# A change to a kernel

A Trainium2 kernel in raw Bass. Each change is traced through the code before it is run; then its result is given, and at the end why.

## The inputs

From the reference program:

~~~python
kernel_name = 'mk_adj_resnorm_d1_adj_r2_8797a3'
_drawn_inputs = setup_inputs
def setup_inputs(seed: int=0):
    np.random.seed(seed)
    _w = jnp.asarray
    def _rec_inputs():
        import jax
        import jax.numpy as jnp
        _gk = jax.random.key(seed)
        x = -0.0002928 + 1 * jax.random.normal(jax.random.fold_in(_gk, 1), (8, 1024, 128), jnp.float32)
        _w = (1.0 + jnp.arange(1024, dtype=jnp.float32)) ** (-0.5)
        _w = _w / _w.mean()
        _pij = jnp.clip(0.0078125 * _w[:, None] * _w[None, :], 0.0, 1.0)
        _a = jax.random.uniform(jax.random.fold_in(_gk, 2), (8, 1024, 1024)) < _pij
        _af = _a.astype(jnp.float32)
        adj = _af
        _nm = jnp.ones((8, 1024), dtype=bool)
        nodemask = jnp.where(_nm, 1.0, 0.0).astype(jnp.float32)
        return (x, adj, nodemask)
    x, adj, nodemask = _rec_inputs()
    def _L0_gnn_setup():
        import jax, jax.numpy as jnp
        import numpy as np
        B, N, C, L = (32, 512, 128, 4)
        def _gru_cell(m, h, w_ih, w_hh, b_ih, b_hh):
            gx = m @ w_ih.T + b_ih
            gh = h @ w_hh.T + b_hh
            xr, xz, xn = jnp.split(gx, 3, axis=-1)
            hr, hz, hn = jnp.split(gh, 3, axis=-1)
            r = jax.nn.sigmoid(xr + hr)
            z = jax.nn.sigmoid(xz + hz)
            n = jnp.tanh(xn + r * hn)
            return (1.0 - z) * n + z * h
        key = jax.random.key(seed)
        ks = jax.random.split(key, 8)
        x = jax.random.normal(ks[0], (B, N, C), dtype=jnp.float32)
        adj = jax.random.randint(ks[1], (B, N, N), 0, 2).astype(jnp.float32)
        mask = jnp.ones((B, N), dtype=jnp.float32)
        s = 1.0 / np.sqrt(C)
        weight = jax.random.uniform(ks[2], (L, C, C), minval=-s, maxval=s, dtype=jnp.float32)
        w_ih = jax.random.uniform(ks[3], (L, 3 * C, C), minval=-s, maxval=s, dtype=jnp.float32)
        w_hh = jax.random.uniform(ks[4], (L, 3 * C, C), minval=-s, maxval=s, dtype=jnp.float32)
        b_ih = jax.random.uniform(ks[5], (L, 3 * C), minval=-s, maxval=s, dtype=jnp.float32)
        b_hh = jax.random.uniform(ks[6], (L, 3 * C), minval=-s, maxval=s, dtype=jnp.float32)
        return {'x': x, 'adj': adj, 'mask': mask, 'weight': weight, 'w_ih': w_ih, 'w_hh': w_hh, 'b_ih': b_ih, 'b_hh': b_hh}
    _L0_gnn_all = _L0_gnn_setup()
    _L0_gnn_in = {k: v for k, v in _L0_gnn_all.items() if k in ('weight', 'w_ih', 'w_hh', 'b_ih', 'b_hh')}
    del _L0_gnn_all
    return {'x': x, 'adj': adj, 'nodemask': nodemask, 'L0_gnn_weight': _L0_gnn_in['weight'], 'L0_gnn_w_ih': _L0_gnn_in['w_ih'], 'L0_gnn_w_hh': _L0_gnn_in['w_hh'], 'L0_gnn_b_ih': _L0_gnn_in['b_ih'], 'L0_gnn_b_hh': _L0_gnn_in['b_hh']}
def setup_inputs(seed=0):
    import zlib
    import numpy as np
    out = dict(_drawn_inputs(seed))
    spreads = {}
    factors = {}
    for name, (base, spread) in spreads.items():
        noise = np.random.default_rng([zlib.crc32(name.encode()), seed]).standard_normal(out[name].shape)
        drawn = base * np.exp(spread * noise) if base else spread * noise
        out[name] = jnp.asarray(drawn.astype(out[name].dtype))
    for name, factor in factors.items():
        out[name] = (out[name] * factor).astype(out[name].dtype)
    return out
~~~

## The kernel

This version passes the check below. Parts that the changes do not touch are left out, as marked.

~~~python
from contextlib import ExitStack
import concourse.bass as bass
from concourse import mybir
F32 = mybir.dt.float32
F32R = mybir.dt.float32r
I32 = mybir.dt.int32
U16 = mybir.dt.uint16
BF16 = mybir.dt.bfloat16
ALU = mybir.AluOpType
ACT = mybir.ActivationFunctionType
AX = mybir.AxisListType
P = 128
EPS = 1e-5
def gnn_kernel(nc, x, adj, nodemask, weight, w_ih, w_hh, b_ih, b_hh, out):
    B, N, C = x.shape
    L = weight.shape[0]
    NB = N // P
    H = N // 2
    HB = NB // 2
    G = 3
    PAIRS = B // 2
    STEPS = 2 * L
    HS = 2 * STEPS
    HS_IN = HS - 4
    ctx = ExitStack()
    with ctx:
        def sb(name, shape, dt=F32):
            return ctx.enter_context(nc.sbuf_tensor(name, shape, dt))
        def sem(name):
            return ctx.enter_context(nc.semaphore(name))
# ... lines 31 to 35 left out
        nat_lo = sb("nat_lo", [P, 2, NB, C], F32R)
        hT = sb("hT", [P, 2, N])
        hT_hi = sb("hT_hi", [P, 2, N], F32R)
        hT_lo = sb("hT_lo", [P, 2, N], F32R)
        S_hi = sb("S_hi", [P, 2, H], F32R)
        S_lo = sb("S_lo", [P, 2, H], F32R)
        work = sb("work", [P, 4, 2, H])
        r_sb, z_sb, t_sb, n_sb = (work[:, i] for i in range(4))
        wx_hi = sb("wx_hi", [P, L, G * C], F32R)
        wx_lo = sb("wx_lo", [P, L, G * C], F32R)
        wh_hi = sb("wh_hi", [P, L, G * C], F32R)
        wh_lo = sb("wh_lo", [P, L, G * C], F32R)
        ident = sb("ident", [P, P])
        ones = sb("ones", [P, 1])
        act_scratch = sb("act_scratch", [P, 1])
        bias = sb("bias", [P, 2, L * G])
        bsum = sb("bsum", [P, L * G])
        mask = sb("mask", [P, B * NB])
        low = sb("low", [P, N], I32)
        lowf = sb("lowf", [P, 1])
        low_sums = sb("low_sums", [P, B * NB])
        low_words = sb("low_words", [P, N], BF16)
        flag = sb("flag", [P, 1], I32)
        stats = sb("stats", [P, NB, 6])
        mv = sb("mv", [P, 2, NB, 2])
        vare = sb("vare", [P, 2, NB])
        mhalf = sb("mhalf", [P, NB])
        rstd = sb("rstd", [P, 2, NB])
        shift = sb("shift", [P, 2, NB])
        p_S = [ctx.enter_context(nc.psum_tensor(f"p_S{h}", [P, H], F32)) for h in range(2)]
        p_r = ctx.enter_context(nc.psum_tensor("p_r", [P, H], F32))
        p_z = ctx.enter_context(nc.psum_tensor("p_z", [P, H], F32))
        p_hn = ctx.enter_context(nc.psum_tensor("p_hn", [P, H], F32))
        p_xn = ctx.enter_context(nc.psum_tensor("p_xn", [P, H], F32))
        p_tr = [ctx.enter_context(nc.psum_tensor(f"p_tr{h}", [P, HB, P], F32)) for h in range(2)]
        p_start = [(p_r, p_z), (p_hn, p_xn), (p_r, p_z), (p_hn, p_xn)]
        p_rows = p_start[L - 1][1][:, G * C:]
        Q = P // 32
        bounce = nc.dram_tensor("bounce", [2, P, H], F32, kind="Internal").ap()
        turned = work[:, 0]
        back = low[:, :].bitcast(F32).rearrange("p (h q j c) -> p h q j c", h=2, q=Q, j=HB)
        def natural(t, s, h):
            return t[:, s, h * HB:(h + 1) * HB].rearrange("p j (q c) -> p q j c", q=Q)
        def flat(t):
            return t[:, :, :].rearrange("p a b -> p (a b)")
        places_start = [work[:, 0:2].rearrange("p a b c -> p (a b c)")[:, 0:N], hT[:, 1],
                        y[:, 0].rearrange("p a b -> p (a b)"), y[:, 1].rearrange("p a b -> p (a b)")]
        w_nat = [t[:, 0:(1 + 2 * G) * C].rearrange("p (q d) -> p q d", d=C) for t in places_start]
        w_tr = work[:, 2:4].rearrange("p a b c -> p (a b c)")[:, 0:L * (1 + G) * C].rearrange("p (l d) -> p l d", l=L)
        bias_rows, mask_rows = (t[:, N - P:N] for t in places_start[0:2])
        ident_zero = sem("ident_zero")
        ident_made = sem("ident_made")
        rows_in = sem("rows_in")
        w_in = [sem(f"w_in{l}") for l in range(L)]
        start_tr = sem("start_tr")
        start_copied = sem("start_copied")
        start_joined = sem("start_joined")
        start_hi = sem("start_hi")
        start_lo = sem("start_lo")
        rows_out = sem("rows_out")
        adj_loaded = [sem(f"adj_loaded{j}") for j in range(NB)]
        adj_ready = sem("adj_ready")
        adj_checked = sem("adj_checked")
        odd_ready = sem("odd_ready")
        ones_made = sem("ones_made")
        x_loaded = [sem(f"x_loaded{s}") for s in range(2)]
        y_loaded = [sem(f"y_loaded{s}") for s in range(2)]
        out_stored = [sem(f"out_stored{s}") for s in range(2)]
        xnat_hi = sem("xnat_hi")
        xnat_lo = sem("xnat_lo")
        x_tr = sem("x_tr")
        xT_hi = sem("xT_hi")
        xT_done = sem("xT_done")
        xT_whole = sem("xT_whole")
        s_done = sem("s_done")
# ... lines 111 to 164 left out
        CHAIN = 5
# ... lines 166 to 169 left out
        def pairs(eng, body):
            body(0, True, False)
            with eng.Fori(1, PAIRS - 1) as p:
                body(p, False, False)
            body(PAIRS - 1, False, True)
        def general(eng, body, stores=False):
            eng.wait_ge(flag_made, 1)
            inexact = eng.value_load(flag[0:1, 0:1], min_val=0, max_val=1)
            if stores:
                eng.wait_ge(out_stored[0], 16 * PAIRS)
                eng.wait_ge(out_stored[1], 16 * (PAIRS + 2))
            with eng.If(inexact != 0):
                with eng.Fori(0, B) as b:
                    body(b)
                if stores:
                    eng.wait_ge(out_stored[1], 16 * (PAIRS + 2 + B))
        def half(h):
            return slice(h * H, (h + 1) * H)
        def quarter(n):
            return slice(n * H // 2, (n + 1) * H // 2)
        LAST_BLOCKS = (slice(0, HB), slice(HB, HB + HB // 2), slice(HB + HB // 2, NB))
        def wait_adj(eng, graph, j, shared=False):
            if not shared:
                eng.wait_ge(adj_ready, NB * graph + j + 1)
            elif j % 2:
                eng.wait_ge(odd_ready, HB * graph + j // 2 + 1)
            else:
                eng.wait_ge(adj_ready, NB * graph + j + 2)
        def by_gate(t):
            return t.rearrange("c (p q) -> c q p", q=G)
        def by_block(t):
            return t.rearrange("c (q p) -> c q p", q=G)
        def store_last(eng, n):
            eng.wait_ge(y_normed, B - 1 + n)
            eng.dma_start(out_v[B - 1][:, LAST_BLOCKS[n]], y[:, 1, LAST_BLOCKS[n]]).then_inc(out_stored[1], 16)
        block = ctx.enter_context(nc.Block())
        @block.sync
        def _(sp):
            def load_layer(l):
                sp.dma_start(w_nat[l][:, 0], weight[l]).then_inc(w_in[l], 16)
                sp.dma_start(w_nat[l][:, 1:1 + G], w_ih[l].rearrange("(p q) d -> p q d", p=P)).then_inc(w_in[l], 16)
                sp.dma_start(w_nat[l][:, 1 + G:], w_hh[l].rearrange("(p q) d -> p q d", p=P)).then_inc(w_in[l], 16)
            def load_rows():
                sp.dma_start(bias_rows[0:L * G], b_ih.rearrange("l (q p) -> (l q) p", p=P)).then_inc(rows_in, 16)
                sp.dma_start(bias_rows[L * G:2 * L * G], b_hh.rearrange("l (q p) -> (l q) p", p=P)).then_inc(rows_in, 16)
                sp.dma_start(mask_rows[0:B * NB], nodemask.rearrange("b (j p) -> (b j) p", p=P)).then_inc(rows_in, 16)
# ... lines 216 to 226 left out
            def next_adj(p, s, first, last, blocks):
                for j in blocks:
                    if s == 0:
                        sp.wait_ge(adj_checked, NB * (2 * p) + j + 1)
                        if first:
                            wait_adj(sp, 1, j, True)
                    else:
                        wait_adj(sp, 2 * p + 2, j)
                    sp.dma_start(adj_in[:, j], adj_v[0 if last else 2 * p + 2 + s, j]).then_inc(adj_loaded[j], 16)
            def store(p, s):
                sp.wait_ge(y_normed, 2 * p + s + 1)
                sp.dma_start(out_v[2 * p + s], y[:, s]).then_inc(out_stored[s], 16)
            def load_y(p, s, first):
                if not first:
                    sp.wait_ge(out_stored[s], 16 * p)
                sp.dma_start(y[:, s], x_v[2 * p + s]).then_inc(y_loaded[s], 16)
            def send_back(p, g, first):
                for h in range(2):
# ... lines 245 to 253 left out
                    elif g == STEPS - 1:
                        sp.wait_ge(y_added, 4 * p + h + 1)
                    else:
                        sp.wait_ge(nat_split, HS_IN * p + 2 * (g - 1) + h + 1)
                    sp.wait_ge(bounce_out[h], 16 * (STEPS * p + g + 1))
                    sp.dma_start(back[:, h].rearrange("p q j c -> p q (j c)"),
                                 bounce[h].rearrange("(q r) (m f) -> (r m) q f", q=Q, m=Q)).then_inc(bounce_back[h], 16)
            def body(p, first, last):
                for g in range(STEPS):
# ... lines 263 to 268 left out
                    elif g == 4:
                        if first:
                            sp.wait_ge(start_tr, L)
                        else:
                            store(p - 1, 0)
                    elif g == 5:
# ... lines 275 to 279 left out
                    if last:
                        pass
                    elif g == 5:
                        for s in range(2):
                            sp.wait_ge(xnat_lo, 2 * p + s + 1)
                            sp.dma_start(x_in[:, s], x_v[2 * p + 2 + s]).then_inc(x_loaded[s], 16)
                    elif g == STEPS - 2:
                        next_adj(p, 1, first, False, range(0, 2))
                    elif g == STEPS - 1:
                        next_adj(p, 1, first, False, range(2, NB))
            pairs(sp, body)
            sp.wait_ge(y0_normed, 1)
            sp.dma_start(out_v[B - 2], y[:, 0]).then_inc(out_stored[0], 16)
            for n in (0, 2):
                store_last(sp, n)
            def graph(b):
                sp.dma_start(adj_in[:, :, :], adj_v[b].rearrange("j p n -> p j n")).then_inc(g_loaded, 16)
                sp.dma_start(x_in[:, 0], x_v[b]).then_inc(g_loaded, 16)
                sp.wait_ge(out_stored[1], 16 * (PAIRS + 2) + 16 * b)
                sp.dma_start(y[:, 0], x_v[b]).then_inc(g_loaded, 16)
                sp.wait_ge(g_normed, b + 1)
                sp.dma_start(out_v[b], y[:, 0]).then_inc(out_stored[1], 16)
            general(sp, graph, stores=True)
        @block.tensor
        def _(pe):
            pe.wait_ge(ident_made, 1)
            def transpose_weights(l):
                px, ph = p_start[l]
                pe.wait_ge(w_in[l], 48)
                if l >= 2:
                    pe.wait_ge(start_lo, l - 1)
                for q in range(G):
                    nc.tensor.transpose(px[:, q * C:(q + 1) * C], w_nat[l][:, 1 + q], ident[:, :])
                nc.tensor.transpose(px[:, G * C:(G + 1) * C], w_nat[l][:, 0], ident[:, :])
                if l == L - 1:
                    pe.wait_ge(rows_in, 48)
                    nc.tensor.transpose(p_rows[:, 0:2 * L * G], bias_rows[0:2 * L * G],
                                        ident[0:2 * L * G, 0:2 * L * G])
                    nc.tensor.transpose(p_rows[:, 2 * L * G:2 * L * G + B * NB], mask_rows[0:B * NB],
                                        ident[0:B * NB, 0:B * NB])
                for q in range(G):
                    last = nc.tensor.transpose(ph[:, q * C:(q + 1) * C], w_nat[l][:, 1 + G + q], ident[:, :])
                last.then_inc(start_tr, 1)
            def join_weights(l):
                pe.wait_ge(start_copied, l + 1)
                nc.tensor.matmul(p_start[l][0][:, 0:G * C], w_tr[:, l, G * C:], w_tr[:, l, 0:G * C],
                                 start=True, stop=True).then_inc(start_joined, 1)
            def transpose_x(p, s, first):
                pe.wait_ge(x_loaded[s], 16 * (p + 1))
                for h in range(2):
                    if not (first and s == 0):
                        pe.wait_ge(xT_done, 4 * p + 2 * s - 2 + h + 1)
                    for i in range(HB):
                        last = nc.tensor.transpose(p_tr[h][:, i, :], x_in[:, s, h * HB + i], ident[:, :])
                    last.then_inc(x_tr, 1)
            transpose_weights(0)
            transpose_x(0, 0, True)
            join_weights(0)
            def transpose_h(p, g, h):
                pe.wait_ge(h_new, HS * p + 2 * g + h + 1)
                for i in range(HB):
                    n0 = h * H + i * P
                    last = nc.tensor.transpose(p_tr[h][:, i, :], hT[:, g % 2, n0:n0 + P], ident[:, :])
                last.then_inc(h_tr, 1)
            def aggregate(p, g, first):
                l, s = divmod(g, 2)
                if first and l == 0:
                    pe.wait_ge(xnat_lo, s + 1)
                    for j in range(NB):
                        wait_adj(pe, s, j, True)
                        for h in range(2):
                            nc.tensor.matmul(p_S[h][:, :], nat_hi[:, s, j], adj_hi[:, s, j, half(h)],
                                             start=(j == 0), stop=False)
                            last = nc.tensor.matmul(p_S[h][:, :], nat_lo[:, s, j], adj_hi[:, s, j, half(h)],
                                                    start=False, stop=(j == NB - 1))
                            if j == NB - 1:
                                last.then_inc(s_done, 1)
                        if s == 0 and 1 <= j < NB - 1:
                            l_next = (j + 1) // 2
                            if j % 2:
                                transpose_weights(l_next)
                            else:
                                join_weights(l_next)
                    return
                if l == 0:
                    pe.wait_ge(xnat_lo, 2 * p + s + 1)
                for n in range(2):
                    for h in range(2):
                        aggregate_part(p, g, h, n)
# ... lines 369 to 378 left out
                                                stop=(j == NB - 1 and part is nat_lo))
                if n == 1:
                    last.then_inc(s_done, 1)
            def product_high(bank, w, l, q, v, start):
                w_h, w_l = w
                cols = slice(q * C, (q + 1) * C)
                nc.tensor.matmul(bank[:, :], w_h[:, l, cols], v[0], start=start, stop=False)
                nc.tensor.matmul(bank[:, :], w_l[:, l, cols], v[0], start=False, stop=False)
            def product_low(bank, w, l, q, v, stop):
                return nc.tensor.matmul(bank[:, :], w[0][:, l, q * C:(q + 1) * C], v[1], start=False, stop=stop)
            def product(bank, w, l, q, v, start, stop):
                product_high(bank, w, l, q, v, start)
                return product_low(bank, w, l, q, v, stop)
            def gates(p, g, h, first, between=None):
                l, s = divmod(g, 2)
                k = 2 * g + h
                if l == 0:
                    pe.wait_ge(xT_hi, 4 * p + k + 1)
                else:
                    pe.wait_ge(h_hi_made, HS_IN * p + k - 4 + 1)
                state = (hT_hi[:, s, half(h)], hT_lo[:, s, half(h)])
                fed = (S_hi[:, h], S_lo[:, h])
                prior = not (first and k == 0)
                if prior:
                    pe.wait_ge(r_act, HS * p + k)
                product_high(p_r, (wh_hi, wh_lo), l, 0, state, True)
                if l == 0:
                    pe.wait_ge(xT_done, 4 * p + k + 1)
                else:
                    pe.wait_ge(h_split, HS_IN * p + k - 4 + 1)
                product_low(p_r, (wh_hi, wh_lo), l, 0, state, False)
                if prior:
                    pe.wait_ge(z_act, HS * p + k)
                product(p_z, (wh_hi, wh_lo), l, 1, state, True, False)
                if prior:
                    pe.wait_ge(t_mul, HS * p + k)
                product(p_hn, (wh_hi, wh_lo), l, 2, state, True, True).then_inc(hn_done, 1)
                if between is not None:
                    between()
                pe.wait_ge(s_hi_made, HS * p + k + 1)
                product_high(p_r, (wx_hi, wx_lo), l, 0, fed, False)
                pe.wait_ge(s_split, HS * p + k + 1)
                product_low(p_r, (wx_hi, wx_lo), l, 0, fed, True).then_inc(r_done, 1)
                product(p_z, (wx_hi, wx_lo), l, 1, fed, False, True).then_inc(z_done, 1)
                if prior:
                    pe.wait_ge(t_add, HS * p + k)
                product(p_xn, (wx_hi, wx_lo), l, 2, fed, True, True).then_inc(xn_done, 1)
            def low_total():
                pe.wait_ge(low_red, 1)
                nc.tensor.matmul(p_S[0][0:1, 0:1], lowf[:, 0:1], ones[:, 0:1], start=True, stop=True).then_inc(low_sum, 1)
            def transpose_last(p, n):
                pe.wait_ge(h_new, HS * p + 2 * STEPS + n)
                bank = (p_tr[1], p_S[0][:, :].rearrange("p (i c) -> p i c", c=C))[n]
                for i in range(HB // 2):
                    n0 = H + quarter(n).start + i * P
                    last = nc.tensor.transpose(bank[:, i, :], hT[:, 1, n0:n0 + P], ident[:, :])
                last.then_inc(h_tr, 1)
            def last_step(p):
                g = STEPS - 1
                pe.wait_ge(flag_made, 1)
                for n in range(2):
                    aggregate_part(p, g, 0, n)
                gates(p, g, 0, False)
                for n in range(2):
                    aggregate_part(p, g, 1, n)
                gates(p, g, 1, False, lambda: transpose_h(p, g, 0))
                for n in range(2):
                    transpose_last(p, n)
            def body(p, first, last):
                for g in range(STEPS):
                    if last and g == STEPS - 1:
                        last_step(p)
                        break
                    if g < 2 and not (first and g == 0):
                        transpose_x(p, g, first)
                    aggregate(p, g, first)
                    if g == 0 and first:
                        pe.wait_ge(start_lo, L)
                        pe.wait_ge(rows_out, 2)
                    for h in range(2):
                        if last and g == STEPS - 2 and h == 1:
                            low_total()
                        gates(p, g, h, first)
            pairs(pe, body)
            def graph(b):
                pe.wait_ge(g_loaded, 48 * b + 48)
                for h in range(2):
                    for i in range(HB):
                        last = nc.tensor.transpose(p_tr[h][:, i, :], x_in[:, 0, h * HB + i], ident[:, :])
                    last.then_inc(g_xtr, 1)
                for l in range(L):
                    if l:
                        pe.wait_ge(g_nat, (L - 1) * b + l)
                    for h in range(2):
                        for j in range(NB):
                            last = nc.tensor.matmul(p_S[h][:, :], x_in[:, 0, j], adj_in[:, j, half(h)],
                                                    start=(j == 0), stop=(j == NB - 1))
                        last.then_inc(g_s, 1)
                    for h in range(2):
                        m = 2 * L * b + 2 * l + h
                        if l == 0:
                            pe.wait_ge(g_xT, 2 * b + h + 1)
                        if l or h:
                            pe.wait_ge(g_dve, CHAIN * m)
                        pe.wait_ge(g_s_out, m + 1)
                        for bank, q, fed, state in ((p_r, 0, True, True), (p_z, 1, True, True),
                                                    (p_hn, 2, False, True), (p_xn, 2, True, False)):
                            terms = []
                            if fed:
                                terms += [(w, g_S[:, half(h)]) for w in (wx_hi, wx_lo)]
                            if state:
                                terms += [(w, hT[:, 0, half(h)]) for w in (wh_hi, wh_lo)]
                            for n, (w, v) in enumerate(terms):
                                last = nc.tensor.matmul(bank[:, :], w[:, l, q * C:(q + 1) * C].bitcast(F32), v,
                                                        start=(n == 0), stop=(n == len(terms) - 1))
                        last.then_inc(g_gates, 1)
                    pe.wait_ge(g_dve, CHAIN * (2 * L * b + 2 * l + 2))
                    for j in range(NB):
                        last = nc.tensor.transpose(p_tr[j // HB][:, j % HB, :], hT[:, 0, j * P:(j + 1) * P], ident[:, :])
                    last.then_inc(g_tr, 1)
            general(pe, graph)
        @block.scalar
        def _(act):
            def copy(dst, src):
                return nc.scalar.activation(dst, src, ACT.Copy)
            act.wait_ge(sums_zero, 1)
            act.wait_ge(ones_made, 1)
            nc.scalar.activation(act_scratch[:, :], ones[:, :], ACT.Sigmoid)
            def split_w_hh(l):
                act.wait_ge(start_tr, l + 1)
                if l == L - 1:
                    act.wait_ge(rows_out, 1)
                copy(by_gate(wh_hi[:, l]), by_block(p_start[l][1][:, 0:G * C]))
            def split_joined(l):
                act.wait_ge(start_joined, l + 1)
                copy(by_gate(wx_hi[:, l]), by_block(p_start[l][0][:, 0:G * C])).then_inc(start_hi, 1)
            def take_adj(p, s, j, first=False):
                act.wait_ge(adj_loaded[j], 16 * (2 * p + s + 1))
                copy(adj_hi[:, s, j], adj_in[:, j]).then_inc(adj_ready, 2 if first else 1)
            def check_adj(p, s, j, first, wrapped):
                act.wait_ge(adj_loaded[j], 16 * (2 * p + s + 1))
                if not (first and s == 1 and j == 0):
                    act.wait_ge(adj_checked, NB * (2 * p + s - 1) + j)
                column = j if wrapped else NB * (2 * p + s) + j
                nc.scalar.activation(low_words[:, :], adj_in[:, j].bitcast(U16)[:, ::2], ACT.Copy,
                                     accum_out=low_sums[:, bass.ds(column, 1)]).then_inc(adj_checked, 1)
            def split_x(p, s, first):
                act.wait_ge(x_loaded[s], 16 * (p + 1))
                if not first:
                    act.wait_ge(s_done, HS * (p - 1) + 2 * (STEPS - 2 + s) + 2)
                copy(nat_hi[:, s], x_in[:, s]).then_inc(xnat_hi, 1)
            def take_xT(p, s):
                for h in range(2):
                    act.wait_ge(x_tr, 4 * p + 2 * s + h + 1)
                    copy(hT_hi[:, s, half(h)], flat(p_tr[h])).then_inc(xT_hi, 1)
            def take_back(p, g, h):
                act.wait_ge(bounce_back[h], 16 * (STEPS * p + g + 1))
                copy(natural(nat_hi, g % 2, h), back[:, h]).then_inc(nat_hi_made, 1)
            def free_turned(p, g, h, first):
                if not (first and g == 0):
                    act.wait_ge(bounce_out[h], 16 * (STEPS * p + g))
            def gate(dst, bank, done, made, func, b, p, k):
                act.wait_ge(done, HS * p + k + 1)
                nc.scalar.activation(dst, bank, func, bias=b).then_inc(made, 1)
            def s_high(p, g, h):
                act.wait_ge(s_done, HS * p + 2 * g + h + 1)
                copy(S_hi[:, h], p_S[h][:, :]).then_inc(s_hi_made, 1)
            def h_high(p, g, h):
                act.wait_ge(h_new, HS * p + 2 * g + h + 1)
                copy(hT_hi[:, g % 2, half(h)], hT[:, g % 2, half(h)]).then_inc(h_hi_made, 1)
            def scale_blocks(s, blocks):
                for j in blocks:
                    last = nc.scalar.activation(y[:, s, j], y[:, s, j], ACT.Identity, bias=shift[:, s, j:j + 1],
                                                scale=rstd[:, s, j:j + 1])
                return last
            def normalise(p, s, blocks):
                act.wait_ge(shift_made, 2 * p + s + 1)
                last = scale_blocks(s, blocks)
                if blocks.stop == NB:
                    last.then_inc(y_normed, 1)
            def normalise_former(blocks):
                last = scale_blocks(0, blocks)
                if blocks.stop == NB:
                    last.then_inc(y0_normed, 1)
            def last_step(p):
# ... lines 564 to 573 left out
                k += 1
                act.wait_ge(shift_made, B - 1)
                normalise_former(range(0, NB // 4))
                free_turned(p, g, 1, False)
                act.wait_ge(r_done, HS * p + k + 1)
                for n in range(2):
                    nc.scalar.activation(r_sb[:, 1, quarter(n)], p_r[:, quarter(n)], ACT.Sigmoid,
                                         bias=b_r).then_inc(r_act, 1)
                gate(z_sb[:, 1], p_z[:, :], z_done, z_act, ACT.Sigmoid, b_z, p, k)
                for n in range(2):
                    act.wait_ge(t_add, HS * p + k + 1 + n)
                    nc.scalar.activation(n_sb[:, 1, quarter(n)], t_sb[:, 1, quarter(n)], ACT.Tanh,
                                         bias=b_n).then_inc(n_act, 1)
            def body(p, first, last):
                checks = [(p, 1, j, first, False) for j in range(NB)]
                checks += [(p + 1, 0, j, False, last) for j in range(NB)]
                for g in range(STEPS):
# ... lines 591 to 595 left out
                    if g == 0:
                        graph_of = (p, 1)
                        places = ((0,), (2,), (4,), (6,)) if first else ((4, 5), (6,), (7,), ())
                    elif g == STEPS - 2 and not last:
                        graph_of = (p + 1, 0)
                        places = ((), (0,), (1, 2), (3, 4, 5))
                    elif g == STEPS - 1 and not last:
                        graph_of = (p + 1, 0)
                        places = ((6,), (7,), (), ())
                    def fill(n):
                        for j in places[n]:
                            take_adj(*graph_of, j, first and g == 0)
                        if g and checks:
                            check_adj(*checks.pop(0))
                        if g in (3, 4) and not first:
                            blocks = (range(0, 2), range(0), range(2, 5), range(5, NB))[n]
                            if len(blocks):
                                normalise(p - 1, g - 3, blocks)
                    early = first and g == 0
                    if l == 0 and not early:
                        take_xT(p, s)
                    s_high(p, g, 0)
                    if not early:
                        fill(0)
                    if 1 <= g <= STEPS - 2:
                        h_high(p, g - 1, 1)
                    if early:
                        s_high(p, g, 1)
                    if g == 0:
                        split_x(p, 1, first)
                    elif g == STEPS - 1 and not last:
                        split_x(p + 1, 0, False)
                    if early:
                        fill(0)
                    else:
                        s_high(p, g, 1)
                    for h in range(2):
                        k = 2 * g + h
                        free_turned(p, g, h, first)
                        gate(r_sb[:, h], p_r[:, :], r_done, r_act, ACT.Sigmoid, bsum[:, G * l:G * l + 1], p, k)
                        gate(z_sb[:, h], p_z[:, :], z_done, z_act, ACT.Sigmoid, bsum[:, G * l + 1:G * l + 2], p, k)
                        if h == 0 and 1 <= g <= STEPS - 2:
                            take_back(p, g - 1, 0)
                        if early:
                            fill(1 + h)
                        elif h == 1:
                            fill(1)
                        gate(n_sb[:, h], t_sb[:, h], t_add, n_act, ACT.Tanh, bias[:, 0, G * l + 2:G * l + 3], p, k)
                        if h == 0:
                            if 1 <= g <= STEPS - 2:
                                take_back(p, g - 1, 1)
                    if early:
                        fill(3)
                    if l < L - 1:
                        h_high(p, g, 0)
                    if not early:
                        fill(2)
                        fill(3)
                    if g == STEPS - 1 and not last:
                        for j in range(0, 4):
                            take_adj(p + 1, 1, j)
            split_x(0, 0, True)
            split_w_hh(0)
            take_adj(0, 0, 0, True)
            take_xT(0, 0)
            split_joined(0)
            for l in range(1, L):
                take_adj(0, 0, 2 * l, True)
                split_w_hh(l)
                split_joined(l)
            act.wait_ge(rows_out, 2)
            pairs(act, body)
            normalise_former(range(NB // 4, NB))
            store_last(act, 1)
            def graph(b):
                for h in range(2):
                    act.wait_ge(g_xtr, 2 * b + h + 1)
                    copy(hT[:, 0, half(h)], flat(p_tr[h])).then_inc(g_xT, 1)
                for l in range(L):
                    for h in range(2):
                        act.wait_ge(g_s, 2 * L * b + 2 * l + h + 1)
                        copy(g_S[:, half(h)], p_S[h][:, :]).then_inc(g_s_out, 1)
                    for h in range(2):
                        m = 2 * L * b + 2 * l + h
                        act.wait_ge(g_gates, m + 1)
                        nc.scalar.activation(r_sb[:, 0], p_r[:, :], ACT.Sigmoid, bias=bsum[:, G * l:G * l + 1])
                        nc.scalar.activation(z_sb[:, 0], p_z[:, :], ACT.Sigmoid,
                                             bias=bsum[:, G * l + 1:G * l + 2]).then_inc(g_rz, 1)
                        act.wait_ge(g_dve, CHAIN * m + 2)
                        nc.scalar.activation(n_sb[:, 0], t_sb[:, 0], ACT.Tanh,
                                             bias=bias[:, 0, G * l + 2:G * l + 3]).then_inc(g_n, 1)
            general(act, graph)
        @block.vector
        def _(dve):
            def lo(dst, src, hi):
                return nc.vector.tensor_tensor(dst, src, hi.bitcast(F32), ALU.subtract)
            nc.vector.memset(ones[:, :], 1.0).then_inc(ones_made, 1)
            nc.vector.memset(low_sums[:, :], 0.0).then_inc(sums_zero, 1)
            def copy_weights(l):
                dve.wait_ge(start_tr, l + 1)
                nc.vector.tensor_copy(w_tr[:, l], p_start[l][0][:, 0:(1 + G) * C]).then_inc(start_copied, 1)
            def split_weights(l):
                dve.wait_ge(start_hi, l + 1)
                lo(by_gate(wh_lo[:, l]), by_block(p_start[l][1][:, 0:G * C]), by_gate(wh_hi[:, l]))
                lo(by_gate(wx_lo[:, l]), by_block(p_start[l][0][:, 0:G * C]), by_gate(wx_hi[:, l])).then_inc(start_lo, 1)
            def split_x(p, s):
                dve.wait_ge(xnat_hi, 2 * p + s + 1)
                lo(nat_lo[:, s], x_in[:, s], nat_hi[:, s]).then_inc(xnat_lo, 1)
            def take_xT(p, s):
                for h in range(2):
                    dve.wait_ge(xT_hi, 4 * p + 2 * s + h + 1)
                    lo(hT_lo[:, s, half(h)], flat(p_tr[h]), hT_hi[:, s, half(h)]).then_inc(xT_done, 1)
            def take_odd(s, j):
                dve.wait_ge(adj_loaded[j], 16 * (s + 1))
                nc.vector.tensor_copy(adj_hi[:, s, j], adj_in[:, j]).then_inc(odd_ready, 1)
            def take_rows():
                nc.vector.tensor_copy(bias[:, :, :].rearrange("p a b -> p (a b)"), p_rows[:, 0:2 * L * G])
                nc.vector.tensor_copy(mask[:, :], p_rows[:, 2 * L * G:2 * L * G + B * NB]).then_inc(rows_out, 1)
            def turn(p, g, h):
                dve.wait_ge(h_new, HS * p + 2 * g + h + 1)
                nc.vector.transpose(turned[:, h].rearrange("p (m j c) -> p m j c", m=Q, j=HB),
                                    hT[:, g % 2, half(h)].rearrange("p (j r m) -> p m j r", j=HB, m=Q)).then_inc(h_turned, 1)
            def take_back(p, g, h):
                dve.wait_ge(nat_hi_made, HS_IN * p + 2 * g + h + 1)
                lo(natural(nat_lo, g % 2, h), back[:, h], natural(nat_hi, g % 2, h)).then_inc(nat_split, 1)
            def residual(p, s, h):
                if h == 0:
                    dve.wait_ge(y_loaded[s], 16 * (p + 1))
                dve.wait_ge(bounce_back[h], 16 * (STEPS * p + STEPS - 2 + s + 1))
                for i in range(HB):
                    j = h * HB + i
                    col = NB * (2 * p + s) + j
                    after = y[:, s, j].rearrange("p (q c) -> p q c", q=Q)
                    last = nc.vector.scalar_tensor_tensor(after, back[:, h, :, i], mask[:, bass.ds(col, 1)], after,
                                                          ALU.mult, ALU.add)
                last.then_inc(y_added, 1)
            def measure(p, s, h):
                dve.wait_ge(y_added, 4 * p + 2 * s + h + 1)
                for i in range(HB):
                    j = h * HB + i
                    last = nc.vector.bn_stats(stats[:, j], y[:, s, j])
                last.then_inc(y_stats, 1)
            def wait_stats(p, s, h):
                dve.wait_ge(y_stats, 4 * p + 2 * s + h + 1)
            def moments(s, h):
                for j in range(h * HB, (h + 1) * HB):
                    last = nc.vector.bn_aggr(mv[:, s, j], stats[:, j])
                if h == 1:
                    last.then_inc(y_aggr, 1)
            def variance_eps(p, s):
                dve.wait_ge(y_aggr, 2 * p + s + 1)
                nc.vector.tensor_scalar(vare[:, s], mv[:, s, :, 1], EPS, None, ALU.add).then_inc(var_eps, 1)
            def graph_moments(p, s):
                for h in range(2):
                    moments(s, h)
                variance_eps(p, s)
            def make_shift(p, s):
                dve.wait_ge(rstd_made, 2 * p + s + 1)
                nc.vector.scalar_tensor_tensor(shift[:, s], mv[:, s, :, 0], -1.0, rstd[:, s], ALU.mult,
                                               ALU.mult).then_inc(shift_made, 1)
            def s_low(p, g, h):
                dve.wait_ge(s_hi_made, HS * p + 2 * g + h + 1)
                lo(S_lo[:, h], p_S[h][:, :], S_hi[:, h]).then_inc(s_split, 1)
            def new_state(p, g, h):
                dve.wait_ge(d_mul, HS * p + 2 * g + h + 1)
                nc.vector.tensor_tensor(hT[:, g % 2, half(h)], n_sb[:, h], t_sb[:, h], ALU.add).then_inc(h_new, 1)
            def h_low(p, g, h):
                dve.wait_ge(h_hi_made, HS_IN * p + 2 * g + h + 1)
                lo(hT_lo[:, g % 2, half(h)], hT[:, g % 2, half(h)], hT_hi[:, g % 2, half(h)]).then_inc(h_split, 1)
            def mask_low():
                dve.wait_ge(adj_checked, B * NB)
                nc.vector.tensor_reduce(lowf[:, :], low_sums[:, :], AX.X, ALU.max).then_inc(low_red, 1)
            def gated(p, k, h, cols, n=0):
                dve.wait_ge(hn_done, HS * p + k + 1)
                dve.wait_ge(r_act, HS * p + k + 1 + n)
                nc.vector.scalar_tensor_tensor(t_sb[:, h, cols], p_hn[:, cols], bias[:, 1, G * L - 1:G * L],
                                               r_sb[:, h, cols], ALU.add, ALU.mult).then_inc(t_mul, 1)
            def candidate(p, k, h, cols, n=0):
                dve.wait_ge(xn_done, HS * p + k + 1)
                dve.wait_ge(t_mul, HS * p + k + 1 + n)
                nc.vector.tensor_tensor(t_sb[:, h, cols], p_xn[:, cols], t_sb[:, h, cols], ALU.add).then_inc(t_add, 1)
            def last_normalise(n):
                dve.wait_ge(rstd_made, B + n)
                for j in range(LAST_BLOCKS[n].start, LAST_BLOCKS[n].stop):
                    last = nc.vector.tensor_scalar(y[:, 1, j], y[:, 1, j], mv[:, 1, j, 0:1], rstd[:, 1, j:j + 1],
                                                   ALU.subtract, ALU.mult)
                last.then_inc(y_normed, 1)
            def last_variance(p, n):
                blocks = LAST_BLOCKS[n]
                dve.wait_ge(y_stats, 4 * p + 2 + n + 1)
                for j in range(blocks.start, blocks.stop):
                    last = nc.vector.bn_aggr(mv[:, 1, j], stats[:, j])
                last.then_inc(y_aggr, 1)
                dve.wait_ge(y_aggr, 2 * p + 1 + n + 1)
                nc.vector.tensor_scalar(vare[:, 1, blocks], mv[:, 1, blocks, 1], EPS, None, ALU.add).then_inc(var_eps, 1)
            def last_half_residual(p):
                dve.wait_ge(y_loaded[1], 16 * (p + 1))
                dve.wait_ge(h_tr, 1)
                for j in range(HB):
                    last = nc.vector.scalar_tensor_tensor(y[:, 1, j], p_tr[0][:, j, :], mask[:, (B - 1) * NB + j:(B - 1) * NB + j + 1],
                                                          y[:, 1, j], ALU.mult, ALU.add)
                last.then_inc(y_added, 1)
            def last_residual(p, n):
                bank = (p_tr[1], p_S[0][:, :].rearrange("p (i c) -> p i c", c=C))[n]
                dve.wait_ge(h_tr, 2 + n)
                for i in range(HB // 2):
                    j = LAST_BLOCKS[1 + n].start + i
                    last = nc.vector.scalar_tensor_tensor(y[:, 1, j], bank[:, i, :], mask[:, (B - 1) * NB + j:(B - 1) * NB + j + 1],
                                                          y[:, 1, j], ALU.mult, ALU.add)
                last.then_inc(y_added, 1)
            def last_measure(p, n):
                dve.wait_ge(y_added, 4 * p + 3 + n + 1)
                for j in range(LAST_BLOCKS[1 + n].start, LAST_BLOCKS[1 + n].stop):
                    last = nc.vector.bn_stats(stats[:, j], y[:, 1, j])
                last.then_inc(y_stats, 1)
# ... lines 811 to 860 left out
            def body(p, first, last):
                for g in range(STEPS):
                    l, s = divmod(g, 2)
                    if last and g == STEPS - 1:
                        last_step(p)
                        break
                    ended = (p, 0) if g == STEPS - 1 else (p - 1, 1) if g == 0 and not first else None
                    if g:
                        new_state(p, g - 1, 1)
# ... lines 870 to 893 left out
                    for h in range(2):
# ... lines 895 to 905 left out
                            take_back(p, g - 1, h)
                        if h == 0:
                            if g == 2 and not first:
                                measure(p - 1, 1, 0)
                            if g in (2, 3) and not first:
                                make_shift(p - 1, g - 2)
                            if last and g == STEPS - 2:
                                dve.wait_ge(low_sum, 1)
                                nc.vector.tensor_scalar(flag[0:1, :], p_S[0][0:1, 0:1], 0.0, None,
                                                        ALU.is_gt).then_inc(flag_made, 1)
                            if first and g == 0:
                                take_odd(1, 1)
                                take_odd(1, 3)
                    if first and g == 0:
                        take_odd(1, 5)
                    new_state(p, g, 0)
                    turn(p, g, 0)
                    if 1 <= g <= 2 and not first:
                        wait_stats(p - 1, g - 1, 1)
                    if l < L - 1:
                        h_low(p, g, 0)
                    if ended:
                        residual(*ended, 1)
                    if first and g == 0:
                        take_odd(1, 7)
                    if 1 <= g <= 2 and not first:
                        graph_moments(p - 1, g - 1)
                    if last and g == STEPS // 2 + 1:
                        mask_low()
            split_x(0, 0)
            copy_weights(0)
            take_odd(0, 1)
            take_xT(0, 0)
            split_weights(0)
            for l in range(1, L):
                copy_weights(l)
                if l == L - 1:
                    take_rows()
                take_odd(0, 2 * l + 1)
                split_weights(l)
            dve.wait_ge(rows_out, 1)
            nc.vector.tensor_tensor(bsum[:, :], bias[:, 0], bias[:, 1], ALU.add).then_inc(rows_out, 1)
            pairs(dve, body)
            def graph(b):
                for l in range(L):
                    for h in range(2):
                        m = 2 * L * b + 2 * l + h
                        n, t, z = n_sb[:, 0], t_sb[:, 0], z_sb[:, 0]
                        dve.wait_ge(g_rz, m + 1)
                        nc.vector.scalar_tensor_tensor(t, p_hn[:, :], bias[:, 1, G * l + 2:G * l + 3],
                                                       r_sb[:, 0], ALU.add, ALU.mult).then_inc(g_dve, 1)
                        dve.wait_ge(g_dve, CHAIN * m + 1)
                        nc.vector.tensor_tensor(t, p_xn[:, :], t, ALU.add).then_inc(g_dve, 1)
                        dve.wait_ge(g_n, m + 1)
                        nc.vector.tensor_tensor(t, hT[:, 0, half(h)], n, ALU.subtract).then_inc(g_dve, 1)
                        dve.wait_ge(g_dve, CHAIN * m + 3)
                        nc.vector.tensor_tensor(t, z, t, ALU.mult).then_inc(g_dve, 1)
                        dve.wait_ge(g_dve, CHAIN * m + 4)
                        nc.vector.tensor_tensor(hT[:, 0, half(h)], n, t, ALU.add).then_inc(g_dve, 1)
                    dve.wait_ge(g_tr, L * b + l + 1)
                    for h in range(2):
                        if l < L - 1:
                            last = nc.vector.tensor_copy(x_in[:, 0, h * HB:(h + 1) * HB], p_tr[h][:, :, :])
                        if l == L - 1:
                            for i in range(HB):
                                j = h * HB + i
                                last = nc.vector.scalar_tensor_tensor(
                                    y[:, 0, j], p_tr[h][:, i, :], mask[:, bass.ds(NB * b + j, 1)], y[:, 0, j],
                                    ALU.mult, ALU.add)
                    last.then_inc(g_nat if l < L - 1 else g_added, 1)
                dve.wait_ge(g_added, b + 1)
                for j in range(NB):
                    last = nc.vector.bn_stats(stats[:, j], y[:, 0, j])
                last.then_inc(g_stats, 1)
                dve.wait_ge(ident_made, 1)
# ... lines 981 to 993 left out
        def _(pool):
# ... lines 995 to 999 left out
            def inverse_deviation(p, s):
                pool.wait_ge(var_eps, 2 * p + s + 1)
                nc.gpsimd.tensor_tensor(rstd[:, s], vare[:, s], mhalf[:, :], ALU.pow).then_inc(rstd_made, 1)
            def body(p, first, last):
                for g in range(STEPS):
                    l, s = divmod(g, 2)
                    if l == 0:
                        for h in range(2):
                            pool.wait_ge(xT_done, 4 * p + 2 * s + h + 1)
                            nc.gpsimd.tensor_tensor(hT[:, s, half(h)], hT_hi[:, s, half(h)].bitcast(F32),
                                                    hT_lo[:, s, half(h)].bitcast(F32), ALU.add).then_inc(xT_whole, 1)
                    for h in range(1 if last and g == STEPS - 1 else 2):
                        k = 2 * g + h
                        if l == 0:
# ... lines 1014 to 1035 left out
            def graph(b):
                pool.wait_ge(g_var, b + 1)
                nc.gpsimd.tensor_tensor(rstd[:, 0], vare[:, 0], mhalf[:, :], ALU.pow).then_inc(g_rstd, 1)
            general(pool, graph)
_INS = ['x', 'adj', 'nodemask', 'L0_gnn_weight', 'L0_gnn_w_ih', 'L0_gnn_w_hh', 'L0_gnn_b_ih', 'L0_gnn_b_hh']
def kernel(**inputs):
# ... lines 1042 to 1047 left out
    for name in _INS:
        a = _np.ascontiguousarray(inputs[name])
        arrays[f"in_{name}_dram"] = a
        args.append(nc.dram_tensor(f"in_{name}_dram", a.shape, _mybir.dt.from_np(a.dtype), kind="ExternalInput").ap())
    out = nc.dram_tensor("out_0_dram", inputs["x"].shape, _mybir.dt.float32, kind="ExternalOutput").ap()
# ... lines 1053 to 1056 left out
~~~

## The check

Each version is built for the chip and then run in the instruction-level simulator with its race detector on. The run must end, and the outputs must be finite and agree with the reference within bounds. A version can fail by a data race, a semaphore race, a deadlock, NaN or inf, wrong values, a read of memory that it has not written, or a refusal by the build. The simulator fills memory that was never written with NaN and refuses most reads of bytes that still belong to an earlier tile.

## Change 1, to the kernel above

~~~diff
--- before.py
+++ after.py
@@ -69,7 +69,7 @@
         p_xn = ctx.enter_context(nc.psum_tensor("p_xn", [P, H], F32))
         p_tr = [ctx.enter_context(nc.psum_tensor(f"p_tr{h}", [P, HB, P], F32)) for h in range(2)]
         p_start = [(p_r, p_z), (p_hn, p_xn), (p_r, p_z), (p_hn, p_xn)]
-        p_rows = p_start[L - 1][1][:, G * C:]
+        p_rows = p_tr[0][:, :, :].rearrange("p a b -> p (a b)")
         Q = P // 32
         bounce = nc.dram_tensor("bounce", [2, P, H], F32, kind="Internal").ap()
         turned = work[:, 0]
@@ -313,6 +313,7 @@
                 nc.tensor.transpose(px[:, G * C:(G + 1) * C], w_nat[l][:, 0], ident[:, :])
                 if l == L - 1:
                     pe.wait_ge(rows_in, 48)
+                    pe.wait_ge(xT_done, 1)
                     nc.tensor.transpose(p_rows[:, 0:2 * L * G], bias_rows[0:2 * L * G],
                                         ident[0:2 * L * G, 0:2 * L * G])
                     nc.tensor.transpose(p_rows[:, 2 * L * G:2 * L * G + B * NB], mask_rows[0:B * NB],
@@ -327,6 +328,8 @@
             def transpose_x(p, s, first):
                 pe.wait_ge(x_loaded[s], 16 * (p + 1))
                 for h in range(2):
+                    if first and s == 1 and h == 0:
+                        pe.wait_ge(rows_out, 1)
                     if not (first and s == 0):
                         pe.wait_ge(xT_done, 4 * p + 2 * s - 2 + h + 1)
                     for i in range(HB):
@@ -412,6 +415,8 @@
                 product(p_z, (wh_hi, wh_lo), l, 1, state, True, False)
                 if prior:
                     pe.wait_ge(t_mul, HS * p + k)
+                else:
+                    pe.wait_ge(start_lo, L)
                 product(p_hn, (wh_hi, wh_lo), l, 2, state, True, True).then_inc(hn_done, 1)
                 if between is not None:
                     between()
@@ -453,8 +458,7 @@
                         transpose_x(p, g, first)
                     aggregate(p, g, first)
                     if g == 0 and first:
-                        pe.wait_ge(start_lo, L)
-                        pe.wait_ge(rows_out, 2)
+                        pe.wait_ge(start_lo, L - 1)
                     for h in range(2):
                         if last and g == STEPS - 2 and h == 1:
                             low_total()
@@ -506,8 +510,6 @@
             nc.scalar.activation(act_scratch[:, :], ones[:, :], ACT.Sigmoid)
             def split_w_hh(l):
                 act.wait_ge(start_tr, l + 1)
-                if l == L - 1:
-                    act.wait_ge(rows_out, 1)
                 copy(by_gate(wh_hi[:, l]), by_block(p_start[l][1][:, 0:G * C]))
             def split_joined(l):
                 act.wait_ge(start_joined, l + 1)
@@ -629,6 +631,8 @@
                         fill(0)
                     else:
                         s_high(p, g, 1)
+                    if early:
+                        act.wait_ge(rows_out, 2)
                     for h in range(2):
                         k = 2 * g + h
                         free_turned(p, g, h, first)
@@ -663,7 +667,6 @@
                 take_adj(0, 0, 2 * l, True)
                 split_w_hh(l)
                 split_joined(l)
-            act.wait_ge(rows_out, 2)
             pairs(act, body)
             normalise_former(range(NB // 4, NB))
             store_last(act, 1)
@@ -939,9 +942,9 @@
             split_weights(0)
             for l in range(1, L):
                 copy_weights(l)
+                take_odd(0, 2 * l + 1)
                 if l == L - 1:
                     take_rows()
-                take_odd(0, 2 * l + 1)
                 split_weights(l)
             dve.wait_ge(rows_out, 1)
             nc.vector.tensor_tensor(bsum[:, :], bias[:, 0], bias[:, 1], ALU.add).then_inc(rows_out, 1)
~~~

### Trace

1. Diff, hunk by hunk.
 - `p_rows` moves from columns 384:512 of `p_start[3][1]`, which is `p_xn`, to all 512 columns of `p_tr[0]`.
 - `transpose_weights(3)` gains `pe.wait_ge(xT_done, 1)` before the two row transposes.
 - `transpose_x` gains `rows_out` >= 1 for first, s = 1, h = 0.
 - `gates` gains `start_lo` >= 4 before `p_hn` when `prior` is false.
 - PE `body` at g = 0 drops to `start_lo` >= 3 and loses `rows_out` >= 2.
 - ACT `split_w_hh(3)` loses `rows_out` >= 1.
 - ACT `rows_out` >= 2 moves from before `pairs` into the first g = 0 trip.
 - DVE `take_odd(0, 7)` now precedes `take_rows()`.

2. Constants: B = 8, N = 1024, C = 128, L = 4, NB = 8, H = 512, HB = 4, G = 3, STEPS = 8. Each PSUM tensor is 512 fp32, one 2 KiB bank; two `p_S`, four gate banks and two `p_tr` make eight. The rows take columns 0:24 and 24:88. The operands keep their shapes, and the output is still fp32 on 128 partitions in one bank. The view uses the same rearrange as `flat(p_tr[h])`, so its form is legal.

3. Is `p_tr[0]` free when the rows are transposed into it? It holds x of graph 0 from `transpose_x(0, 0, True)`. ACT reads it in `take_xT(0, 0)` h = 0 and then increments `xT_hi`. DVE waits for `xT_hi` >= 1, reads the same bank through `lo(hT_lo..., flat(p_tr[h]), ...)` and increments `xT_done` to 1. Value 1 therefore follows both readers. Pool's sum reads `hT_hi` and `hT_lo`, which are SBUF. A second increment, for h = 1, concerns `p_tr[1]`. The row write is ordered behind both readers by `pe.wait_ge(xT_done, 1)`.

4. Can that wait hang? `transpose_weights(3)` runs in `aggregate(0, 0)` at j = 5, after `transpose_x(0, 0, True)`. ACT reaches `take_xT(0, 0)` after `split_x`, `split_w_hh(0)` and `take_adj(0, 0, 0, True)`, none of which needs j = 5. DVE reaches its `take_xT` after `copy_weights(0)` and `take_odd(0, 1)`. Its `split_weights(0)` comes later, and PE has already asked for `start_lo` >= 2 in the same call, so DVE must have passed `take_xT` by then anyway. No cycle passes through this wait.

5. Do the rows reach `take_rows()` complete? The `start_tr` increment to 4 sits on the last `ph` transpose, issued after the row transposes. The Trainium skill's tensor engine page states that MATMULs start and complete in program order, so value 4 covers them. DVE waits for it in `copy_weights(3)`, ahead of `take_rows()`. Moving `take_odd(0, 7)` between them only adds a wait for `adj_loaded[7]` >= 16. The initial adjacency loads are in omitted lines; the same wait already stood on this queue before `split_weights(3)`. `take_odd` writes `adj_hi[:, 0, 7]` and touches no PSUM.

6. Does anything overwrite the rows before they are copied? The next write to `p_tr[0]` is `transpose_x(0, 1, True)` at g = 1. It now waits for `rows_out` >= 1, incremented by the second copy in `take_rows()`. The first copy stands ahead of it on DVE, whose queue the skill calls strict FIFO, and the same in-order treatment already covered `rows_out` 1 in the bank's old location. `transpose_h` runs only in `last_step`. The gates of g = 0 write `p_r`, `p_z`, `p_hn` and `p_xn`. Trip p = 1 gets first = False, far later. So the bank has one owner at a time here.

7. ACT without `rows_out` >= 1 in `split_w_hh(3)`: was that wait guarding a shared bank? It kept ACT's read of `p_xn` apart from DVE's read of the rows in `p_xn`. The PSUM page warns that two engines on one bank and quadrant collide even when both read. Now `take_rows()` reads `p_tr[0]`. DVE's `copy_weights(3)` reads `p_hn` while ACT reads `p_xn`: two banks. DVE's next `p_xn` read is `split_weights(3)`, behind `start_hi` >= 4, which ACT raises after both of its reads. PE's `join_weights(3)` writes `p_hn` after `start_copied` >= 4. ACT's `p_xn` read is covered on its producer side by `start_tr` >= 4.

8. PE at g = 0 with `start_lo` >= 3: which gate banks may still be in use? Value 3 means `split_weights(2)` finished reading `p_start[2]` = (`p_r`, `p_z`); ACT's reads precede it through `start_hi` >= 3. `gates(0, 0, 0, True)` first writes `p_r` with layer 0 weights, ready since value 1, then `p_z`. Layer 3 occupies only `p_hn` and `p_xn`. Neither is read by the first two products.

9. `p_hn` next: `prior = not (first and k == 0)` is false exactly for this call, so the else branch waits for `start_lo` >= 4. That follows `split_weights(3)`, the last reader of `p_hn` and `p_xn`. The `p_xn` product stands later on the same queue, so it is behind the same wait. At k = 1 and after, `prior` is true and `t_mul`, `t_add` order the banks; PE has already passed value 4.

10. Could the `start_lo` >= 4 wait block its own producer? `split_weights(3)` needs `start_hi` 4, hence `start_joined` 4, which PE issued at j = 6. DVE must also pass `take_rows()` before it, which waits on nothing, and `take_odd(0, 7)`, also needed at j = 7. ACT needs `take_adj(0, 0, 6, True)` first, which j = 6 itself requires (4 calls of 2 = 8). All these precede the gates.

11. ACT's moved wait: does any instruction before it use `bias` or `bsum`? For p = 0, g = 0, early order is `s_high` h = 0, `s_high` h = 1, `split_x(0, 1, True)`, `fill(0)` = `take_adj(0, 1, 0, True)`, then `act.wait_ge(rows_out, 2)`. With g = 0 no check runs. None reads bias. The first sigmoid with `bsum` is in the h loop after it. The printed lines of `body` around 591 to 595 are omitted; printed code shows no earlier use. DVE raises `rows_out` to 2 before `pairs`, needing only ACT work already issued, so no hang.

12. The removed PE wait for `rows_out` >= 2 might have shielded SBUF overlays. `bias_rows` lies in `work[:, 0]` (`r_sb`), `mask_rows` in `hT[:, 1]`, and `w_tr` in `work[:, 2:4]`. ACT writes `r_sb` after `r_done`, behind the row transposes on PE. DVE writes `t_sb` after `hn_done`, behind every join. Pool writes `hT[:, 1]` after `xT_done` >= 3, behind `transpose_x(0, 1)`. DVE's own bias and mask reads follow `dve.wait_ge(rows_out, 1)`. `rows_out` has one incrementing engine, so no wait has competing sources.

13. Weighing: no place stayed open on the printed lines. The riskiest access is the reuse of `p_tr[0]` for the rows; `pe.wait_ge(xT_done, 1)` closes its start and `pe.wait_ge(rows_out, 1)` its end. The second is the early start of the gates, closed by `start_lo` >= 3 and then >= 4. The forecast is a pass, with small doubt for omitted lines of `body` and the startup loads.

Verdict before the run: it passes the check (chance of passing: 90 in 100).

### Result

The version passed the check. It also gave the right result on a Trainium2 chip.

## Why change 1 passed

A near version failed with a data race:

~~~text
PsumBankConflict: PSUM bank conflict (core 0): DVE READ(p_xn) and the earlier Activation READ(p_xn) both use PSUM bank 5, partitions 0-31, and nothing orders them: the earlier instruction is Activation instruction #15 and engine DVE is only synchronized with Activation instructions through #13.
Prior Instruction I-3511 : ACT Activation wait:S[start_tr]>=4 out=[dt.float32r@wh_hi_set+1152:[[1536, 128], [1, 3], [3, 128]]] in=[dt.float32@p_xn_set:[[512, 128], [1, 384]], 0, 1, 0] func=ActivationFunctionType.Copy 
Current Instruction I-4818 : DVE TensorCopy out=[dt.float32@bias_set:[[24, 128], [1, 24]]] in=[dt.float32@p_xn_set+384:[[512, 128], [1, 24]]] 
~~~

From that version to this one:

~~~diff
--- before.py
+++ after.py
@@ -70,5 +70,5 @@
         p_tr = [ctx.enter_context(nc.psum_tensor(f"p_tr{h}", [P, HB, P], F32)) for h in range(2)]
         p_start = [(p_r, p_z), (p_hn, p_xn), (p_r, p_z), (p_hn, p_xn)]
-        p_rows = p_start[L - 1][1][:, G * C:]
+        p_rows = p_tr[0][:, :, :].rearrange("p a b -> p (a b)")
         Q = P // 32
         bounce = nc.dram_tensor("bounce", [2, P, H], F32, kind="Internal").ap()
@@ -314,4 +314,5 @@
                 if l == L - 1:
                     pe.wait_ge(rows_in, 48)
+                    pe.wait_ge(xT_done, 1)
                     nc.tensor.transpose(p_rows[:, 0:2 * L * G], bias_rows[0:2 * L * G],
                                         ident[0:2 * L * G, 0:2 * L * G])
@@ -328,4 +329,6 @@
                 pe.wait_ge(x_loaded[s], 16 * (p + 1))
                 for h in range(2):
+                    if first and s == 1 and h == 0:
+                        pe.wait_ge(rows_out, 1)
                     if not (first and s == 0):
                         pe.wait_ge(xT_done, 4 * p + 2 * s - 2 + h + 1)
@@ -415,5 +418,4 @@
                 else:
                     pe.wait_ge(start_lo, L)
-                    pe.wait_ge(rows_out, 1)
                 product(p_hn, (wh_hi, wh_lo), l, 2, state, True, True).then_inc(hn_done, 1)
                 if between is not None:
~~~

The easiest place to break is layer 3's start-up, where change 1 deletes `act.wait_ge(rows_out, 1)` from `split_w_hh`. ACT then copies `p_start[3][1][:, 0:G * C]`, which is `p_xn`, as soon as `start_tr` reaches 4. DVE's `take_rows()` runs after `copy_weights(3)`, which waits for the same value, so nothing orders the two engines.

The near version kept the rows in `p_xn`. Its message names the pair: ACT I-3511, waiting `S[start_tr]>=4` and reading `p_xn` columns 0 to 383 into `wh_hi`, and DVE I-4818, reading `p_xn_set+384` into `bias`. The columns are disjoint, but both use bank 5. The message reports an unordered same-bank pair. The PSUM page says two engines on one bank and quadrant at once collide, reads against reads included. In the kernel before the change, the deleted wait held ACT until both row copies were done.

Here `p_rows = p_tr[0][:, :, :].rearrange("p a b -> p (a b)")` takes DVE's read out of that bank. Two waits then own `p_tr[0]`: `pe.wait_ge(xT_done, 1)` puts the row transposes behind graph 0's ACT and DVE readers, and `pe.wait_ge(rows_out, 1)` in `transpose_x` puts graph 1's x behind the row copies. The near version on a chip: not run.

The trace in hindsight. Step 7 decided it: with the ACT wait gone, it set ACT's `p_xn` read against the `p_tr[0]` read of `take_rows()`, and cited the read-against-read collision that the near version's message reports. Steps 3 and 6 closed the new bank's start and end. Recounted: the row columns 0:24 and 24:88, the fourth `take_adj` bringing `adj_ready` to 8, and `start_lo` >= 2 in `transpose_weights(3)` all agree with the code.

Steps 5 and 11 left doubts over the omitted start-up loads and the omitted lines of `body`; the simulator pass settles them for the check. The separate chip run shows a right result there.

To carry over. When a wait that kept two engines' reads of one PSUM bank apart is removed, check that the reads now fall in different banks or quadrants or are still ordered in another way, disjoint columns not being enough, and, where data moved to a new bank, that its earlier readers and next writer are ordered against the moved data.
